# A change to a kernel

A Trainium2 kernel in raw Bass. Each change is traced through the code before it is run; then its result is given, and at the end why.

## The inputs

From the reference program:

~~~python
kernel_name = 'mk_adaln_d1_jaxref_r8_eb1c79'
~~~

The reference program's inputs, by name, type and shape:

~~~text
L0_attn_hidden_states: float32 [2, 512, 512]
L0_attn_Wq: float32 [4096, 512]
L0_attn_bq: float32 [4096]
L0_attn_Wk: float32 [1024, 512]
L0_attn_bk: float32 [1024]
L0_attn_Wv: float32 [1024, 512]
L0_attn_bv: float32 [1024]
L0_attn_Wo: float32 [512, 4096]
L0_attn_M: float32 [8, 128, 128]
L0_attn_z: float32 [8, 128]
L0_ffn_base_W: float32 [512, 512]
L0_ffn_base_b: float32 [512]
L0_ffn_router_W: float32 [15, 512]
L0_ffn_router_b: float32 [15]
L0_ffn_A: float32 [8, 16, 512]
L0_ffn_B: float32 [8, 512, 16]
L0_ffn_expert_map: int32 [15]
L0_c: float32 [2, 512]
L0_wmod: float32 [512, 3072]
~~~

## The kernel

This version passes the check below. Parts that the changes do not touch are left out, as marked.

~~~python
from contextlib import ExitStack
import concourse.bass as bass
from concourse import mybir
F32 = mybir.dt.float32
F32R = mybir.dt.float32r
I32 = mybir.dt.int32
ALU = mybir.AluOpType
ACT = mybir.ActivationFunctionType
AX = mybir.AxisListType
P = 128
B, S, HID = 2, 512, 512
HEADS, D = 8, 128
G = 4
KC = HID // P
TILES = B * S // P
TPB = TILES // B
UNITS = B * HEADS
E, R = 8, 16
NR = 2 * E - 1
ER = E * R
FW = HID + ER + NR + 1
FH = FW // 2
FB = HID - FH
EPS_DEN = 1e-6
EPS_LN = 1e-5
GATE_MIN = 0.25
# ... lines 27 to 35 stand in the diff
            return ctx.enter_context(nc.sbuf_tensor(name, shape, dt))
        def sem(name):
            return ctx.enter_context(nc.semaphore(name))
        x_sb = sb("x_sb", [P, TILES, HID])
        hn = sb("hn", [P, 2, HID])
        hfull = sb("hfull", [P, 2, HID])
        HT = sb("HT", [P, B, 2, KC, S], F32R)
        WQ = sb("WQ", [P, 2, HEADS, KC, D], F32R)
        sig, ql = [], []
        for b in range(B):
# ... lines 46 to 52 stand in the diff
        ident = sb("ident", [P, P])
        zcol = sb("zcol", [P, HEADS, 32])
        rfull = sb("rfull", [P, S])
        rrow = sb("rrow", [P, S], F32R)
        gates = sb("gates", [P, 2, B, HID])
        mrow = sb("mrow", [P, HID])
        et = sb("et", [P, 2, S])
        brow = sb("brow", [P, FW], F32R)
        pick = sb("pick", [P, HEADS], F32R)
        pick_b = sb("pick_b", [P, 2], F32R)
        msk = sb("msk", [P, 8])
# ... lines 64 to 68 left out
        mods = sb("mods", [P, 4, KC, B])
        stat = sb("stat", [P, TILES, 2, 6])
        mv = sb("mv", [P, 2, TILES, 2])
        rs = sb("rs", [P, 2, 6, TILES])
# ... lines 73 to 81 left out
        WQf = WQ[:, :, :, :, :].rearrange("p l h k d -> p (l h k d)")
        qhi = [HTf[:, 0, :].rearrange("p (h s) -> p h s", h=HEADS),
               WQf[:, 0:HEADS * S].rearrange("p (h s) -> p h s", h=HEADS)]
        h2 = HTf[:, 1, 0:2 * 2 * HID].rearrange("p (a l k t) -> p a l k t", a=2, l=2, k=KC)
        fhi = WQf[:, HEADS * S:HEADS * S + KC * FW].rearrange("p (k n) -> p k n", k=KC)
        flo3 = HTf[:, 1, 4 * HID:4 * HID + 3 * FW].rearrange("p (k n) -> p k n", k=3)
# ... lines 88 to 93 stand in the diff
        ps_main = [bank[0], bank[1]]
        ps_den = bank[2]
        ps_bc = [bank[3], bank[4]]
        ps_t = [bank[5], bank[6]]
        ps_h = bank[3:7]
        ps_mod = bank[7]
        ps_ffn = [[bank[5], bank[6]], [bank[3], bank[4]]]
        def mod_bank(i):
            return (ps_den if i == 1 else ps_mod)[:, :]
# ... lines 103 to 109 stand in the diff
        bias_in = sem("bias_in")
        const = sem("const")
        ec_ready, silu_ready = sem("ec_ready"), sem("silu_ready")
        setup = sem("setup")
        mask_ready, zcol_ready, brow_ready = sem("mask_ready"), sem("zcol_ready"), sem("brow_ready")
        mod_done, mrow_ready, modT_done, mods_ready = sem("mod_done"), sem("mrow_ready"), sem("modT_done"), sem("mods_ready")
# ... lines 116 to 126 stand in the diff
        fr_done, f_done, rmax_ready, rexp_ready, route, hw_ready = sem("fr_done"), sem("f_done"), sem("rmax_ready"), sem("rexp_ready"), sem("route"), sem("hw_ready")
        hwT_done, hwh_ready, hwl_ready, l_done = sem("hwT_done"), sem("hwh_ready"), sem("hwl_ready"), sem("l_done")
        fg_ready, res_ready, out_in = sem("fg_ready"), sem("res_ready"), sem("out_in")
        block = ctx.enter_context(nc.Block())
        item = {name: i for i, name in enumerate(ITEMS)}
        def slot(name):
            return item[name] % RING
# ... lines 134 to 136 left out
        def _(sp):
            def released(name):
                i = int(name[-1]) if name != "lb" else 0
                if name.startswith("mod"):
# ... lines 141 to 149 stand in the diff
            def load(name):
                n = item[name]
                if n >= RING:
                    released(ITEMS[n - RING])
                dst = ring[:, n % RING, :]
                i = int(name[-1]) if name != "lb" else 0
                if name.startswith("mod"):
                    src = wmod_d[MODS[i][1]]
                elif name.startswith("wq"):
                    src = wq_d[i]
                elif name.startswith("wo"):
                    src = wo_d[i]
                elif name.startswith("fw"):
                    dst = dst[:, 0:2 * FW].rearrange("p (k n) -> p k n", k=2)[:, :, 0:FW - 1]
# ... lines 164 to 169 stand in the diff
                sp.dma_start(x_sb[:, t, :], x_d[t]).then_inc(x_in[t], 16)
            load("mod0")
            load("mod1")
            load("wq0")
            sp.dma_start(bqs[:, 0, :], bq_d).then_inc(bq_in, 16)
            sp.dma_start(zin[:, :], z_d).then_inc(z_in, 16)
            for t in range(TPB, TILES):
                sp.dma_start(x_sb[:, t, :], x_d[t]).then_inc(x_in[t], 16)
            load("wq1")
            sp.dma_start(mT[:, :, :], m_d).then_inc(m_in, 16)
# ... lines 180 to 187 left out
        def _(pool):
            pool.memset(sct[:, :, :], 0.0).then_inc(const, 1)
            pool.memset(ident[:, :], 0.0).then_inc(const, 1)
# ... lines 191 to 194 left out
            pool.memset(braw, 0.0).then_inc(const, 1)
            pool.wait_ge(const, 5)
            for p in (0, 32):
# ... lines 198 to 224 stand in the diff
            pool.memset(flo1[:, FW - 1:FW].bitcast(F32), 0.0).then_inc(const, 1)
            for i in range(2):
                landed(pool, f"fw{i}")
                src = ring[:, slot(f"fw{i}"), 0:2 * FW].rearrange("p (k n) -> p k n", k=2)[:, :, 0:FW - 1]
# ... lines 229 to 246 stand in the diff
                                      scale=mods[:, 2 * layer + 1, k, b:b + 1])
            def ln1_chunk(n):
# ... lines 249 to 258 stand in the diff
                act.wait_ge(t_done, n + 1)
                act.wait_ge(mods_ready, 4)
                act.wait_ge(lo_ready, n - 1)
                if t >= 2:
                    act.wait_ge(f_done, t - 1)
# ... lines 264 to 270 stand in the diff
                act.wait_ge(q_done, u + 1)
                if u == 0:
                    act.wait_ge(bq_ready, 1)
# ... lines 274 to 276 left out
                act.activation(et[:, u % 2, :], ps_main[u % 2][:, :], ACT.Relu, bias=bqs[:, 2, h:h + 1], scale=-1.0).then_inc(neg_ready, 1)
                act.wait_ge(neg_ready, u + 1)
                act.activation(et[:, u % 2, :], et[:, u % 2, :], ACT.Exp, scale=-1.0).then_inc(e_ready, 1)
            def q_hi(n):
                b, h = divmod(n, HEADS)
                if h == 0:
                    act.wait_ge(q_done, HEADS * (b + 1))
                act.wait_ge(qn_ready, n + 1)
# ... lines 285 to 319 stand in the diff
                    t = s - 2
                    act.wait_ge(rmax_ready, t + 1)
# ... lines 322 to 324 left out
        def _(dve):
            steps = [0]
            def step(ins):
                steps[0] += 1
                ins.then_inc(setup, 1)
                dve.wait_ge(setup, steps[0])
# ... lines 331 to 335 left out
            def stats(n, layer, t):
                dve.bn_stats(stat[:, t, layer, :], x_sb[:, t, :]).then_inc(st_ready, 1)
                dve.wait_ge(st_ready, 2 * n + 1)
                dve.bn_aggr(mv[:, layer, t, :], stat[:, t, layer, :]).then_inc(st_ready, 1)
            def rsqrt(n, layer, lo, hi):
# ... lines 341 to 345 left out
                for i in range(3):
                    if hi - lo == 1:
                        step(dve.scalar_tensor_tensor(out=t, in0=y, scalar=hv, in1=y, op0=ALU.mult, op1=ALU.mult))
                    else:
                        step(dve.tensor_tensor(t, y, y, ALU.mult))
                        step(dve.tensor_tensor(t, t, hv, ALU.mult))
                    ins = dve.scalar_tensor_tensor(out=y, in0=t, scalar=1.5, in1=y, op0=ALU.add, op1=ALU.mult)
                    if i < 2:
                        step(ins)
# ... lines 355 to 367 stand in the diff
                dve.wait_ge(wqh_ready, h + 1)
                src = ring[:, slot(f"wq{h // 4}"), :].rearrange("p (h n) -> p h n", h=4)[:, h % 4, :]
                hi, lo = (WQ[:, l, h, :, :].rearrange("p k d -> p (k d)") for l in range(2))
# ... lines 371 to 377 stand in the diff
                else:
                    step(dve.tensor_reduce(dst, src, AX.X, ALU.add))
                    dve.tensor_scalar(dst, dst, 1.0, None, ALU.add).then_inc(mods_ready, 1)
            def gate_finish(n):
                dve.wait_ge(gate_done, n + 1)
# ... lines 383 to 389 stand in the diff
                                         op1=ALU.mult).then_inc(gate_ready, 1)
            def sig_q(u):
                b, h = divmod(u, HEADS)
                dve.wait_ge(e_ready, u + 1)
                dve.scalar_tensor_tensor(out=sig[b][:, h, :], in0=ps_main[u % 2][:, :], scalar=bqs[:, 1, h:h + 1],
                                         in1=et[:, u % 2, :], op0=ALU.add, op1=ALU.max).then_inc(sig_ready, 1)
            def recip(b, half):
                cols = slice(half * S // 2, (half + 1) * S // 2)
                dve.wait_ge(den_done, 2 * b + 2)
                step(dve.tensor_scalar(rfull[:, cols], ps_den[:, cols], EPS_DEN, None, ALU.add))
                step(dve.reciprocal(rfull[:, cols], rfull[:, cols]))
                if half == 1:
                    if b == 1:
                        dve.wait_ge(bc_done, HEADS)
                    step(dve.tensor_scalar(rrow[:, :], rfull[:, :], 1.0, None, ALU.mult))
                    dve.scalar_tensor_tensor(out=rrow[:, :], in0=rrow[:, :].bitcast(F32), scalar=msk[:, 0:1],
                                             in1=rfull[:, :], op0=ALU.mult, op1=ALU.add).then_inc(rrow_ready, 1)
            def q_norm(n):
                b, h = divmod(n, HEADS)
                dve.wait_ge(bc_done, n + 1)
# ... lines 410 to 424 stand in the diff
            dve.wait_ge(st_ready, 2 * TPB)
            rsqrt(0, 0, 0, TPB)
            for t in range(TPB):
                apply(t, 0, t)
            dve.wait_ge(const, 3)
            idq = ident[:, :].rearrange("p (j i) -> p j i", j=4)
            for a in range(2):
                step(dve.tensor_tensor(pick[:, 4 * a:4 * a + 4], idq[:, :, a], idq[:, :, a + 2], ALU.add))
            step(dve.tensor_reduce(msk[:, 2:3], idq[:, :, 2:4], AX.XY, ALU.add))
            step(dve.tensor_scalar(msk[:, 0:1], msk[:, 2:3], -1.0, None, ALU.mult))
            step(dve.tensor_scalar(msk[:, 1:2], ident[:, 32:33], -1.0, None, ALU.mult))
# ... lines 436 to 517 stand in the diff
                dve.tensor_tensor(et[:, 0, :], ps_main[t % 2][:, :], gates[:, 0, b, :], ALU.mult).then_inc(og_ready, 1)
                dve.wait_ge(og_ready, t + 1)
                dve.tensor_tensor(x_sb[:, t, :], et[:, 0, :], x_sb[:, t, :], ALU.add).then_inc(x2_ready, 1)
# ... lines 521 to 525 left out
            def route_weights(t):
# ... lines 527 to 538 left out
                dve.tensor_tensor(hw.rearrange("p (e r) -> p e r", e=E),
                                  ps_ffn[t % 2][1][:, FB:FB + ER].rearrange("p (e r) -> p e r", e=E),
                                  w8s.unsqueeze(2).broadcast_to([P, E, R]), ALU.mult).then_inc(hw_ready, 1)
            def hw_lo(t):
                dve.wait_ge(hwh_ready, t + 1)
                dve.tensor_tensor(hwT[:, 1, :], ps_mod[:, 0:P], hwT[:, 0, :].bitcast(F32), ALU.subtract).then_inc(hwl_ready, 1)
            def ffn_out(t):
                b = t // TPB
                dve.wait_ge(l_done, t + 1)
                dve.tensor_tensor(et[:, 1, 0:FH], ps_ffn[t % 2][0][:, 0:FH], gates[:, 1, b, 0:FH], ALU.mult).then_inc(fg_ready, 1)
                dve.tensor_tensor(et[:, 1, FH:HID], ps_ffn[t % 2][1][:, 0:FB], gates[:, 1, b, FH:HID], ALU.mult).then_inc(fg_ready, 1)
# ... lines 550 to 561 stand in the diff
                    dve.wait_ge(st_ready, 2 * (TILES + s + 1))
                if 0 <= s - 3 < TILES:
                    hw_lo(s - 3)
# ... lines 565 to 590 stand in the diff
                                    skip_group_check=True)
                ins.then_inc(mod_done, 1)
            def mod_transpose(i):
                pe.wait_ge(mrow_ready, i + 1)
                for k in range(KC):
                    ins = pe.transpose(mod_bank(i)[:, k * P:(k + 1) * P], mod_row(i)[:, k * P:(k + 1) * P], ident[:, :])
                ins.then_inc(modT_done, 1)
            def gate_rows(n, i):
                pe.wait_ge(mrow_ready, i + 1)
# ... lines 600 to 618 stand in the diff
                pe.wait_ge(hn_ready, TILES + t + 1)
# ... lines 620 to 633 stand in the diff
                for k in range(KC):
                    if h == 0:
                        pe.wait_ge(lo_ready, KC * b + k + 1)
                    for w, a in ((0, 0), (0, 1), (1, 0)):
                        ins = pe.matmul(ps_main[u % 2][:, :], WQ[:, w, h, k, :], HT[:, b, a, k, :],
                                        start=(n == 0), stop=(n == 3 * KC - 1))
                        n += 1
                ins.then_inc(q_done, 1)
            def den(b, a):
                pe.wait_ge(sig_ready, HEADS * b + 4 * a + 4)
# ... lines 644 to 650 stand in the diff
                    ins = pe.matmul(ps_den[32 * j:32 * j + 32, :], zcol[:, 4 * a + j, :], sig[b][:, 4 * a + j, :],
                                    start=(a == 0), stop=(a == 1), skip_group_check=True)
                ins.then_inc(den_done, 1)
            def spread(n):
                b, h = divmod(n, HEADS)
                if h == 0:
                    pe.wait_ge(rrow_ready, b + 1)
                if n >= 2:
                    pe.wait_ge(qn_ready, n - 1)
                pe.matmul(ps_bc[n % 2][:, :], pick[:, h:h + 1].broadcast_to([P, P]), rrow[:, :], start=True,
                          stop=True).then_inc(bc_done, 1)
            def fold(h):
# ... lines 663 to 672 stand in the diff
                if heads[0] == 0:
                    if t == 0:
                        pe.wait_ge(mwl_ready, HEADS)
# ... lines 676 to 687 stand in the diff
            def ffn(t):
                pe.wait_ge(lo_ready, TILES + t + 1)
                if t == 0:
                    pe.wait_ge(fwl_ready, KC)
                    pe.wait_ge(const, 8)
                if t == 1:
                    pe.wait_ge(qn_ready, UNITS)
# ... lines 695 to 698 left out
                for half in (1, 0):
                    dst = ps_ffn[t % 2][half][:, 0:FH]
                    cols = slice(half * FH, (half + 1) * FH)
                    pe.matmul(dst, pick_b[:, 0:1].broadcast_to([P, P]), brow[:, cols], start=True, stop=False)
                    for k in range(KC):
                        pe.matmul(dst, h2[:, t % 2, 0, k, :], fhi[:, k, cols], start=False, stop=False)
                        pe.matmul(dst, h2[:, t % 2, 0, k, :], flo(k)[:, cols], start=False, stop=False)
                        ins = pe.matmul(dst, h2[:, t % 2, 1, k, :], fhi[:, k, cols], start=False, stop=(k == KC - 1))
                    ins.then_inc(fr_done if half else f_done, 1)
# ... lines 708 to 714 stand in the diff
            def lora(t):
                pe.wait_ge(hwl_ready, t + 1)
                if t == 0:
                    pe.wait_ge(lbl_ready, 1)
                for dst, cols in ((ps_ffn[t % 2][0][:, 0:FH], slice(0, FH)), (ps_ffn[t % 2][1][:, 0:FB], slice(FH, HID))):
# ... lines 720 to 770 stand in the diff
                    ln2_transpose(s - 1)
                if 0 <= s - 3 < TILES:
# ... lines 773 to 812 left out
~~~

## The check

Each version is built for the chip and then run in the instruction-level simulator with its race detector on. The run must end, and the outputs must be finite and agree with the reference within bounds. A version can fail by a data race, a semaphore race, a deadlock, NaN or inf, wrong values, a read of memory that it has not written, or a refusal by the build. The simulator fills memory that was never written with NaN and refuses most reads of bytes that still belong to an earlier tile. The race detector takes semaphore waits and drains, with what follows from them, as order. Queue order serves between TensorE's matmuls and transposes, except in the row-tile case below; on another engine it does not order a compute instruction's write after an earlier compute instruction's read, whatever the distance. It also counts as data races, when nothing orders them, two engines on one PSUM bank and 32-partition quadrant, reads included; two matmuls from different row tiles of one tiling mode into one bank and quadrant; and two Pool instructions in which different Q7 cores both read or both write the same 16 partitions, the cores being counted from each operand's start partition. A wait on an engine's compute instruction covers its earlier compute instructions. Most reads of SBUF or PSUM bytes last written under another tensor's name are refused, padding included.

## Change 1, to the kernel above

~~~diff
--- before.py
+++ after.py
@@ -27,9 +27,11 @@
 SCALING = 2.0
 RING = 3
 SLOT = G * HID
-MODS = [("sa", 0), ("ca", 1), ("ga", 2), ("sb", 3), ("cb", 4), ("gb", 5)]
-ITEMS = ["mod0", "mod1", "wq0", "wq1", "mod2"] + [f"wo{h}" for h in range(HEADS)] \
-    + ["mod3", "mod4", "fw0", "fw1", "lb", "mod5"]
+MODS = [("sa", 0), ("ca", 1), ("ga", 2), ("gb", 5), ("sb", 3), ("cb", 4)]
+MOD_STEPS = {2: 2, 5: 3, 9: 4, 11: 5}
+FOLD_STEPS = {8: (0, 1), 9: (2,), 10: (3,), 11: (4,), 12: (5,), 13: (6,), 14: (7,)}
+ITEMS = ["mod0", "mod1", "wq0", "wq1", "mod2", "mod3", "wo0", "wo1", "wo2", "wo3", "mod4", "wo4", "wo5", "mod5",
+         "wo6", "wo7", "fw0", "fw1", "lb"]
 def build(nc, x_d, c_d, wmod_d, wq_d, bq_d, z_d, wo_d, m_d, fw_d, lb_d, bb_d, rb_d, map_d, out_d):
     with ExitStack() as ctx:
         def sb(name, shape, dt=F32):
@@ -46,7 +48,10 @@
             at = nc.sbuf_base
             sig.append(sb(f"sig{b}", [P, HEADS, S]))
             ql.append(nc.alloc_sbuf_tensor_at(f"ql{b}", [P, HEADS, S], F32R, offset=at))
-        MW = sb("MW", [P, 2, HEADS, HID], F32R)
+        MW_hi = sb("MW_hi", [P, HEADS, HID], F32R)
+        at = nc.sbuf_base
+        wosum = sb("wosum", [P, HEADS, HID])
+        MW = [MW_hi, nc.alloc_sbuf_tensor_at("MW_lo", [P, HEADS, HID], F32R, offset=at)]
         ring = sb("ring", [P, RING, SLOT])
         mT = sb("mT", [P, HEADS, D])
         lb_hi = sb("lb_hi", [P, HID], F32R)
@@ -88,6 +93,8 @@
         flo1 = WQf[:, HEADS * S + KC * FW:HEADS * S + (KC + 1) * FW]
         lbs = [lb_hi[:, :], WQf[:, HEADS * S + (KC + 1) * FW:HEADS * S + (KC + 1) * FW + HID]]
         braw = gates[:, 0, :, :].rearrange("p b n -> p (b n)")[:, 0:FW]
+        def ln_tile(n):
+            return et[:, n % 2, :] if n in (2, 3) else hn[:, n % 2, :]
         def flo(k):
             return flo3[:, k, :] if k < 3 else flo1
         bank = [ctx.enter_context(nc.psum_tensor(f"bank{i}", [P, 512], F32)) for i in range(8)]
@@ -103,7 +110,7 @@
         def mod_row(i):
             return (rfull if i == 1 else mrow)[:, :]
         def gate_bank(n):
-            return ps_den if n == 0 else ps_mod
+            return ps_mod if n % 2 else ps_den
         x_in = [sem(f"x_in{t}") for t in range(TILES)]
         ring_in = [sem(f"ring_in{s}") for s in range(RING)]
         c_in, z_in, bq_in, m_in, map_in = sem("c_in"), sem("z_in"), sem("bq_in"), sem("m_in"), sem("map_in")
@@ -116,11 +123,14 @@
         gate_done, gate_ready = sem("gate_done"), sem("gate_ready")
         gate_tmp = sem("gate_tmp")
         st_ready, newton = sem("st_ready"), sem("newton")
+        full_first = sem("full_first")
         hn_ready, t_done, full_ready, hi_ready, lo_ready = sem("hn_ready"), sem("t_done"), sem("full_ready"), sem("hi_ready"), sem("lo_ready")
-        wqh_ready, wql_ready = sem("wqh_ready"), sem("wql_ready")
+        wq_first = sem("wq_first")
+        wqh_ready, wql_ready, wql_pool = sem("wqh_ready"), sem("wql_ready"), sem("wql_pool")
         q_done, neg_ready, e_ready, bq_ready, sig_ready = sem("q_done"), sem("neg_ready"), sem("e_ready"), sem("bq_ready"), sem("sig_ready")
         den_done, r_ready, rrow_ready = sem("den_done"), sem("r_ready"), sem("rrow_ready")
-        bc_done, qn_ready, qh_act, qh_pool, ql_ready = sem("bc_done"), sem("qn_ready"), sem("qh_act"), sem("qh_pool"), sem("ql_ready")
+        bc_done, qn_ready, qh_act, qh_pool = sem("bc_done"), sem("qn_ready"), sem("qh_act"), sem("qh_pool")
+        ql_ready, ql_pool = sem("ql_ready"), sem("ql_pool")
         woa_ready, wos_ready, mw_done, mwh_ready, mwl_ready = sem("woa_ready"), sem("wos_ready"), sem("mw_done"), sem("mwh_ready"), sem("mwl_ready")
         fwh_ready, fwl_ready, lbh_ready, lbl_ready = sem("fwh_ready"), sem("fwl_ready"), sem("lbh_ready"), sem("lbl_ready")
         o_done, og_ready, x2_ready = sem("o_done"), sem("og_ready"), sem("x2_ready")
@@ -141,9 +151,9 @@
                     sp.wait_ge(mod_done, i + 1)
                 elif name.startswith("wq"):
                     sp.wait_ge(wqh_ready, 4 * i + 4)
-                    sp.wait_ge(wql_ready, 4 * i + 4)
+                    sp.wait_ge(wql_pool if i else wql_ready, HEADS // 2)
                 elif name.startswith("wo"):
-                    sp.wait_ge(mw_done, i + 1)
+                    sp.wait_ge(wos_ready, i + 1)
                 elif name.startswith("fw"):
                     sp.wait_ge(fwh_ready, i + 1)
                     sp.wait_ge(fwl_ready, 2 * i + 2)
@@ -164,6 +174,9 @@
                     src = fw_d[:, 2 * i:2 * i + 2, :]
                 else:
                     dst, src = dst[:, 0:HID], lb_d
+                if name == "wq0":
+                    sp.dma_start(dst[:, 0:KC * D], src[:, 0:KC * D]).then_inc(wq_first, 16)
+                    dst, src = dst[:, KC * D:SLOT], src[:, KC * D:SLOT]
                 sp.dma_start(dst, src).then_inc(ring_in[n % RING], 16)
             sp.dma_start(cin[:, :, :], c_d).then_inc(c_in, 16)
             for t in range(TPB):
@@ -198,27 +211,41 @@
                 pool.dma_start(braw[p:p + 1, 0:HID], bb_d).then_inc(bias_in, 16)
                 pool.dma_start(braw[p:p + 1, HID + ER:HID + ER + NR], rb_d).then_inc(bias_in, 16)
             def wq_hi(h):
-                if h % 4 == 0:
+                if h == 0:
+                    pool.wait_ge(wq_first, 16)
+                elif h in (1, 4):
                     landed(pool, f"wq{h // 4}")
                 src = ring[:, slot(f"wq{h // 4}"), :].rearrange("p (h n) -> p h n", h=4)[:, h % 4, :]
                 pool.tensor_scalar(WQ[:, 0, h, :, :].rearrange("p k d -> p (k d)"), src, 1.0, 1.0,
                                    ALU.mult, ALU.mult).then_inc(wqh_ready, 1)
-            def q_hi(n):
+            def wq_lo(h):
+                pool.wait_ge(wqh_ready, h + 1)
+                src = ring[:, slot(f"wq{h // 4}"), :].rearrange("p (h n) -> p h n", h=4)[:, h % 4, :]
+                hi, lo = (WQ[:, l, h, :, :].rearrange("p k d -> p (k d)") for l in range(2))
+                pool.tensor_tensor(lo, src, hi.bitcast(F32), ALU.subtract).then_inc(wql_pool, 1)
+            def q_split(n):
                 b, h = divmod(n, HEADS)
                 if h == 1:
                     pool.wait_ge(q_done, HEADS * (b + 1))
                 pool.wait_ge(qn_ready, n + 1)
                 pool.tensor_scalar(qhi[b][:, h, :], sig[b][:, h, :], 1.0, 1.0, ALU.mult, ALU.mult).then_inc(qh_pool, 1)
-            def wo_add(h):
+                pool.wait_ge(qh_pool, n // 2 + 1)
+                pool.tensor_tensor(ql[b][:, h, :], sig[b][:, h, :], qhi[b][:, h, :].bitcast(F32),
+                                   ALU.subtract).then_inc(ql_pool, 1)
+            def wo_sum(h):
                 landed(pool, f"wo{h}")
                 w = ring[:, slot(f"wo{h}"), :]
                 pool.tensor_tensor(w[:, 0:2 * HID], w[:, 0:2 * HID], w[:, 2 * HID:4 * HID], ALU.add).then_inc(woa_ready, 1)
+                pool.wait_ge(woa_ready, h + 1)
+                pool.tensor_tensor(wosum[:, h, :], w[:, 0:HID], w[:, HID:2 * HID], ALU.add).then_inc(wos_ready, 1)
             for h in range(HEADS):
                 wq_hi(h)
+                if h >= HEADS // 2:
+                    wq_lo(h)
             for h in range(HEADS):
-                wo_add(h)
+                wo_sum(h)
             for n in range(1, HEADS, 2):
-                q_hi(n)
+                q_split(n)
             pool.wait_ge(q_done, UNITS)
             pool.memset(fhi[:, :, FW - 1:FW].bitcast(F32), 0.0).then_inc(const, 1)
             pool.memset(flo3[:, :, FW - 1:FW].bitcast(F32), 0.0).then_inc(const, 1)
@@ -229,18 +256,25 @@
                 pool.tensor_scalar(fhi[:, 2 * i:2 * i + 2, 0:FW - 1], src, 1.0, 1.0, ALU.mult, ALU.mult).then_inc(fwh_ready, 1)
             landed(pool, "lb")
             pool.tensor_scalar(lbs[0], ring[:, slot("lb"), 0:HID], 1.0, 1.0, ALU.mult, ALU.mult).then_inc(lbh_ready, 1)
+            for k in range(KC):
+                pool.wait_ge(fwh_ready, k // 2 + 1)
+                raw = ring[:, slot(f"fw{k // 2}"), 0:2 * FW].rearrange("p (k n) -> p k n", k=2)[:, k % 2, 0:FW - 1]
+                pool.tensor_tensor(flo(k)[:, 0:FW - 1], raw, fhi[:, k, 0:FW - 1].bitcast(F32),
+                                   ALU.subtract).then_inc(fwl_ready, 1)
+            pool.wait_ge(lbh_ready, 1)
+            pool.tensor_tensor(lbs[1], ring[:, slot("lb"), 0:HID], lbs[0].bitcast(F32), ALU.subtract).then_inc(lbl_ready, 1)
             for n in range(HEADS + 1, UNITS, 2):
-                q_hi(n)
+                q_split(n)
         @block.scalar
         def _(act):
             act.wait_ge(c_in, 16)
             act.activation(ce[:, 0, :, :], cin[:, :, :], ACT.Exp, scale=-1.0).then_inc(ec_ready, 1)
             def mod_evac(i):
                 act.wait_ge(mod_done, i + 1)
-                if i in (2, 4, 5):
-                    act.wait_ge(modT_done, {2: 1, 4: 3, 5: 4}[i])
-                if i == 3:
-                    act.wait_ge(gate_done, B)
+                if i in (2, 5):
+                    act.wait_ge(modT_done, {2: 1, 5: 3}[i])
+                if i in (3, 4):
+                    act.wait_ge(gate_done, {3: B, 4: 2 * B}[i])
                 act.activation(mod_row(i), mod_bank(i), ACT.Copy).then_inc(mrow_ready, 1)
             def modulate(n, layer, b, k, dst, src):
                 return act.activation(dst, src, ACT.Identity, bias=mods[:, 2 * layer, k, b:b + 1],
@@ -249,10 +283,13 @@
                 b, k = divmod(n, KC)
                 act.wait_ge(t_done, TPB * (b + 1))
                 act.wait_ge(mods_ready, 2)
+                if n == 0:
+                    modulate(n, 0, b, k, HT[:, b, 0, k, :], ps_h[k][:, :]).then_inc(hi_ready, 1)
+                    return
                 if n >= 2:
                     act.wait_ge(lo_ready, n - 1)
                 modulate(n, 0, b, k, hfull[:, n % 2, :], ps_h[k][:, :]).then_inc(full_ready, 1)
-                act.wait_ge(full_ready, n + 1)
+                act.wait_ge(full_ready, n)
                 act.activation(HT[:, b, 0, k, :], hfull[:, n % 2, :], ACT.Copy).then_inc(hi_ready, 1)
             def ln2_tile(t):
                 n = TILES + t
@@ -264,7 +301,7 @@
                 for k in range(KC):
                     ins = modulate(n, 1, t // TPB, k, hfull[:, n % 2, k * P:(k + 1) * P], ps_den[:, k * P:(k + 1) * P])
                 ins.then_inc(full_ready, 1)
-                act.wait_ge(full_ready, n + 1)
+                act.wait_ge(full_ready, n)
                 act.activation(h2[:, t % 2, 0, :, :].rearrange("p k t -> p (k t)"), hfull[:, n % 2, :],
                                ACT.Copy).then_inc(hi_ready, 1)
             def exp_q(u):
@@ -285,35 +322,33 @@
                 act.activation(qhi[b][:, h, :], sig[b][:, h, :], ACT.Copy).then_inc(qh_act, 1)
             def mw_hi(h):
                 act.wait_ge(mw_done, h + 1)
-                act.activation(MW[:, 0, h, :], ps_t[h % 2][:, :], ACT.Copy).then_inc(mwh_ready, 1)
+                act.activation(MW[0][:, h, :], ps_t[h % 2][:, :], ACT.Copy).then_inc(mwh_ready, 1)
             mod_evac(0)
             mod_evac(1)
             for n in range(KC):
                 ln1_chunk(n)
             for u in range(UNITS):
-                if u == 3:
-                    mod_evac(2)
-                if 6 <= u < 14:
-                    mw_hi(u - 6)
-                if u in (13, 15):
-                    mod_evac(3 + (u - 13) // 2)
+                if u in MOD_STEPS:
+                    mod_evac(MOD_STEPS[u])
+                for h in FOLD_STEPS.get(u - 1, ()):
+                    mw_hi(h)
                 exp_q(u)
-                if u in (2, 3):
-                    ln1_chunk(2 * u)
-                    ln1_chunk(2 * u + 1)
-                if u >= 12:
-                    q_hi(2 * (u - 12))
+                if u == 5:
+                    ln1_chunk(KC)
+                if 5 <= u < 8:
+                    ln1_chunk(u)
+                if 11 <= u < 15:
+                    q_hi(2 * (u - 11))
             for s in range(TILES + 3):
-                if s in (1, 2):
-                    q_hi(4 + 4 * s)
-                    q_hi(6 + 4 * s)
+                if s in (1, 2, 3):
+                    q_hi(6 + 2 * s)
+                if s == 3:
+                    q_hi(14)
                 if 0 <= s - 3 < TILES:
                     act.wait_ge(hwT_done, s - 2)
                     if s - 3 >= 1:
                         act.wait_ge(l_done, s - 3)
                     act.activation(hwT[:, 0, :], ps_mod[:, 0:P], ACT.Copy).then_inc(hwh_ready, 1)
-                if s == 1:
-                    mod_evac(5)
                 if 0 <= s - 1 < TILES:
                     ln2_tile(s - 1)
                 if 0 <= s - 2 < TILES:
@@ -355,13 +390,18 @@
                 ins.then_inc(newton, 1)
                 dve.wait_ge(newton, n + 1)
             def apply(n, layer, t):
-                if n >= 2:
+                if n >= TPB:
                     dve.wait_ge(t_done, n - 1)
-                dve.tensor_scalar(hn[:, n % 2, :], x_sb[:, t, :], mv[:, layer, t, 0:1], rs[:, layer, 2, t:t + 1],
+                dve.tensor_scalar(ln_tile(n), x_sb[:, t, :], mv[:, layer, t, 0:1], rs[:, layer, 2, t:t + 1],
                                   ALU.subtract, ALU.mult).then_inc(hn_ready, 1)
             def split_lo(n, dst):
                 dve.wait_ge(hi_ready, n + 1)
                 dve.tensor_tensor(dst[1], hfull[:, n % 2, :], dst[0].bitcast(F32), ALU.subtract).then_inc(lo_ready, 1)
+            def ln1_full_first():
+                dve.wait_ge(hi_ready, 1)
+                dve.tensor_scalar(hfull[:, 0, :], ps_h[0][:, :], mods[:, 1, 0, 0:1], mods[:, 0, 0, 0:1],
+                                  ALU.mult, ALU.add).then_inc(full_first, 1)
+                dve.wait_ge(full_first, 1)
             def ln1_lo(n):
                 split_lo(n, [HT[:, n // KC, l, n % KC, :] for l in range(2)])
             def wq_lo(h):
@@ -371,7 +411,7 @@
                 dve.tensor_tensor(lo, src, hi.bitcast(F32), ALU.subtract).then_inc(wql_ready, 1)
             def mod_finish(i, n):
                 dve.wait_ge(modT_done, n + 1)
-                src = mod_bank([0, 1, 3, 4][i]).rearrange("p (k q r) -> p k r q", k=KC, q=4)[:, :, 0:B, :]
+                src = mod_bank([0, 1, 4, 5][i]).rearrange("p (k q r) -> p k r q", k=KC, q=4)[:, :, 0:B, :]
                 dst = mods[:, i, :, :]
                 if i % 2 == 0:
                     dve.tensor_reduce(dst, src, AX.X, ALU.add).then_inc(mods_ready, 1)
@@ -383,7 +423,7 @@
                 src = gate_bank(n)
                 g, b = divmod(n, 2)
                 dst = gates[:, g, b, :]
-                tmp = et[:, 1, :] if g else rfull[:, :]
+                tmp = rfull[:, :]
                 step(dve.tensor_scalar(dst, src[:, :], 0.0, 0.5, ALU.is_ge, ALU.subtract))
                 step(dve.scalar_tensor_tensor(out=tmp, in0=src[:, :], scalar=4.0, in1=dst, op0=ALU.mult, op1=ALU.mult))
                 dve.scalar_tensor_tensor(out=dst, in0=tmp, scalar=2.0 * GATE_MIN, in1=dst, op0=ALU.max,
@@ -410,15 +450,11 @@
                 dve.tensor_tensor(sig[b][:, h, :], sig[b][:, h, :], ps_bc[n % 2][:, :], ALU.mult).then_inc(qn_ready, 1)
             def q_lo(n):
                 b, h = divmod(n, HEADS)
-                dve.wait_ge(qh_pool if h % 2 else qh_act, n // 2 + 1)
+                dve.wait_ge(qh_act, n // 2 + 1)
                 dve.tensor_tensor(ql[b][:, h, :], sig[b][:, h, :], qhi[b][:, h, :].bitcast(F32), ALU.subtract).then_inc(ql_ready, 1)
-            def wo_sum(h):
-                dve.wait_ge(woa_ready, h + 1)
-                w = ring[:, slot(f"wo{h}"), :]
-                dve.tensor_tensor(w[:, 0:HID], w[:, 0:HID], w[:, HID:2 * HID], ALU.add).then_inc(wos_ready, 1)
             def mw_lo(h):
                 dve.wait_ge(mwh_ready, h + 1)
-                dve.tensor_tensor(MW[:, 1, h, :], ps_t[h % 2][:, :], MW[:, 0, h, :].bitcast(F32), ALU.subtract).then_inc(mwl_ready, 1)
+                dve.tensor_tensor(MW[1][:, h, :], ps_t[h % 2][:, :], MW[0][:, h, :].bitcast(F32), ALU.subtract).then_inc(mwl_ready, 1)
             for t in range(TPB):
                 dve.wait_ge(x_in[t], 16)
                 stats(t, 0, t)
@@ -436,82 +472,71 @@
             for b in range(B):
                 step(dve.tensor_reduce(msk[:, 4 + b:5 + b], idq[:, :, b], AX.X, ALU.add))
             dve.tensor_tensor(pick_b[:, 0:1], ident[:, 0:1], ident[:, 32:33], ALU.add).then_inc(mask_ready, 1)
+            wq_lo(0)
             mod_finish(0, 0)
             mod_finish(1, 1)
-            wq_lo(0)
-            for n in range(KC):
-                ln1_lo(n)
+            dve.wait_ge(mods_ready, 2)
+            ln1_full_first()
+            ln1_lo(0)
+            ln1_lo(1)
             wq_lo(1)
+            ln1_lo(2)
+            ln1_lo(3)
+            wq_lo(2)
+            wq_lo(3)
             dve.wait_ge(bq_in, 16)
             step(dve.tensor_scalar(bqs[:, 1, :], bqs[:, 0, :], 1.0, None, ALU.add))
             dve.tensor_scalar(bqs[:, 2, :], bqs[:, 0, :], -1.0, None, ALU.mult).then_inc(bq_ready, 1)
-            for t in range(TPB, TILES):
-                dve.wait_ge(x_in[t], 16)
-                stats(t, 0, t)
-            wq_lo(2)
             for u in range(UNITS):
-                if u == 0:
+                for h in FOLD_STEPS.get(u - 1, ()):
+                    mw_lo(h)
+                if u in (10, 12):
+                    mod_finish(u // 2 - 3, u // 2 - 3)
+                if u in (9, 10):
+                    recip(0, u - 9)
+                if u in (0, 1):
+                    for t in (TPB + 2 * u, TPB + 2 * u + 1):
+                        dve.wait_ge(x_in[t], 16)
+                        stats(t, 0, t)
+                if u == 2:
                     dve.wait_ge(st_ready, 2 * TILES)
                     rsqrt(1, 0, TPB, TILES)
-                    apply(4, 0, 4)
-                    apply(5, 0, 5)
+                if u in (3, 4):
+                    apply(2 * u - 2, 0, 2 * u - 2)
+                    apply(2 * u - 1, 0, 2 * u - 1)
+                if u in (6, 7):
+                    gate_finish(u - 4)
+                if 11 <= u < 15:
+                    q_norm(2 * (u - 11))
+                    q_norm(2 * (u - 11) + 1)
+                if 12 <= u:
+                    q_lo(2 * (u - 12))
+                sig_q(u)
                 if u == 1:
-                    apply(6, 0, 6)
-                    apply(7, 0, 7)
-                if u in (4, 5):
-                    gate_finish(u - 4)
-                if 5 <= u < 13:
-                    wo_sum(u - 5)
-                if u == 14:
-                    mod_finish(2, 2)
-                if u >= 12:
-                    q_norm(2 * (u - 12))
-                    q_norm(2 * (u - 12) + 1)
-                sig_q(u)
-                if u == 0:
-                    wq_lo(3)
-                if u in (1, 2):
-                    wq_lo(2 + 2 * u)
-                    wq_lo(3 + 2 * u)
+                    dve.wait_ge(bias_in, 64)
+                    step(dve.tensor_scalar(brow[:, :], braw, 1.0, None, ALU.mult))
+                    dve.scalar_tensor_tensor(out=brow[:, :], in0=brow[:, :].bitcast(F32), scalar=msk[:, 1:2], in1=braw,
+                                             op0=ALU.mult, op1=ALU.add).then_inc(brow_ready, 1)
+                    dve.wait_ge(brow_ready, 1)
                 if u == 2:
                     dve.wait_ge(z_in, 16)
                     dve.wait_ge(const, 4)
                     for a in range(2):
                         dve.tensor_copy(zcol[:, 4 * a:4 * a + 4, a::2],
                                         zin[:, 4 * a:4 * a + 4].unsqueeze(2).broadcast_to([P, 4, 16])).then_inc(zcol_ready, 1)
-                    dve.wait_ge(bias_in, 64)
-                    step(dve.tensor_scalar(brow[:, :], braw, 1.0, None, ALU.mult))
-                    dve.scalar_tensor_tensor(out=brow[:, :], in0=brow[:, :].bitcast(F32), scalar=msk[:, 1:2], in1=braw,
-                                             op0=ALU.mult, op1=ALU.add).then_inc(brow_ready, 1)
-                    dve.wait_ge(brow_ready, 1)
-                if u in (2, 3):
-                    ln1_lo(2 * u)
-                    ln1_lo(2 * u + 1)
-                if u == 7:
+                if u in (3, 4):
+                    gate_finish(u - 3)
+                if u == 5:
+                    ln1_lo(KC)
+                if 5 <= u < 8:
+                    ln1_lo(u)
+                if u == 8:
                     dve.wait_ge(map_in, 16)
                     step(dve.tensor_copy(mapf[:, :], mapi[:, :]))
                     for e in range(E):
                         step(dve.tensor_scalar(oneh[:, e, :], mapf[:, :], float(e), None, ALU.is_equal))
-                if u in (9, 10):
-                    recip(0, u - 9)
-                if 6 <= u < 14:
-                    mw_lo(u - 6)
-                if u >= 13:
-                    q_lo(2 * (u - 13))
-                    q_lo(2 * (u - 13) + 1)
-            q_lo(6)
-            q_lo(7)
-            mod_finish(3, 3)
             recip(1, 0)
             recip(1, 1)
-            for i in range(2):
-                dve.wait_ge(fwh_ready, i + 1)
-                raw = ring[:, slot(f"fw{i}"), 0:2 * FW].rearrange("p (k n) -> p k n", k=2)
-                for k in range(2 * i, 2 * i + 2):
-                    dve.tensor_tensor(flo(k)[:, 0:FW - 1], raw[:, k % 2, 0:FW - 1], fhi[:, k, 0:FW - 1].bitcast(F32),
-                                      ALU.subtract).then_inc(fwl_ready, 1)
-            dve.wait_ge(lbh_ready, 1)
-            dve.tensor_tensor(lbs[1], ring[:, slot("lb"), 0:HID], lbs[0].bitcast(F32), ALU.subtract).then_inc(lbl_ready, 1)
             def attn_out(t):
                 b = t // TPB
                 dve.wait_ge(o_done, t + 1)
@@ -550,12 +575,9 @@
                 dve.wait_ge(fg_ready, 2 * t + 2)
                 dve.tensor_tensor(x_sb[:, t, :], et[:, 1, :], x_sb[:, t, :], ALU.add).then_inc(res_ready, 1)
             for s in range(TILES + 3):
-                if s in (1, 2):
-                    for n in (4 + 4 * s, 6 + 4 * s):
-                        q_norm(n)
-                        q_norm(n + 1)
-                        q_lo(n)
-                        q_lo(n + 1)
+                if s == 3:
+                    q_norm(14)
+                    q_norm(15)
                 if s < TILES:
                     attn_out(s)
                     stats(TILES + s, 1, s)
@@ -565,26 +587,31 @@
                 if s < TILES:
                     rsqrt(2 + s, 1, s, s + 1)
                     apply(TILES + s, 1, s)
+                if s < 3:
+                    q_norm(8 + 2 * s)
+                    q_norm(9 + 2 * s)
                 if 0 <= s - 1 < TILES:
                     split_lo(TILES + s - 1, [h2[:, (s - 1) % 2, l, :, :].rearrange("p k t -> p (k t)") for l in range(2)])
+                if s in (1, 2, 3):
+                    q_lo(6 + 2 * s)
+                if s == 3:
+                    q_lo(14)
                 if 0 <= s - 2 < TILES:
                     route_max(s - 2)
                 if 0 <= s - 3 < TILES:
                     ffn_out(s - 3)
                 if 0 <= s - 2 < TILES:
                     route_weights(s - 2)
-                if s in (1, 2):
-                    gate_finish(s + 1)
         @block.tensor
         def _(pe):
             def mod_rows(i):
                 landed(pe, f"mod{i}")
                 if i == 0:
                     pe.wait_ge(silu_ready, 1)
-                if i in (2, 4, 5):
-                    pe.wait_ge(mods_ready, {2: 1, 4: 3, 5: 4}[i])
-                if i == 3:
-                    pe.wait_ge(gate_ready, B)
+                if i in (2, 5):
+                    pe.wait_ge(mods_ready, {2: 1, 5: 3}[i])
+                if i in (3, 4):
+                    pe.wait_ge(gate_ready, {3: B, 4: 2 * B}[i])
                 w = ring[:, slot(f"mod{i}"), :].rearrange("p (k n) -> p k n", k=KC)
                 for k in range(KC):
                     ins = pe.matmul(mod_bank(i)[32 * k:32 * k + 32, :], sct[:, k, :], w[:, k, :], start=True, stop=True,
@@ -600,19 +627,18 @@
                 if n == 0:
                     pe.wait_ge(mask_ready, 1)
                     pe.wait_ge(mods_ready, 2)
-                if n == 3:
-                    pe.wait_ge(gate_ready, 3)
                 b = n % 2
                 pe.matmul(gate_bank(n)[:, :], msk[:, 4 + b:5 + b].broadcast_to([P, P]), mrow[:, :], start=True,
                           stop=True).then_inc(gate_done, 1)
             def ln1_transpose(t):
                 pe.wait_ge(hn_ready, t + 1)
                 if t >= TPB:
-                    pe.wait_ge(full_ready, KC)
+                    pe.wait_ge(full_first, 1)
+                    pe.wait_ge(full_ready, KC - 1)
                 if t == 0:
                     pe.wait_ge(const, 3)
                 for k in range(KC):
-                    ins = pe.transpose(ps_h[k][:, (t % TPB) * P:(t % TPB + 1) * P], hn[:, t % 2, k * P:(k + 1) * P],
+                    ins = pe.transpose(ps_h[k][:, (t % TPB) * P:(t % TPB + 1) * P], ln_tile(t)[:, k * P:(k + 1) * P],
                                        ident[:, :])
                 ins.then_inc(t_done, 1)
             def ln2_transpose(t):
@@ -620,14 +646,16 @@
                 if t == 0:
                     pe.wait_ge(rrow_ready, 2)
                 else:
-                    pe.wait_ge(full_ready, TILES + t)
+                    pe.wait_ge(full_ready, TILES + t - 1)
                 for k in range(KC):
-                    ins = pe.transpose(ps_den[:, k * P:(k + 1) * P], hn[:, t % 2, k * P:(k + 1) * P], ident[:, :])
+                    ins = pe.transpose(ps_den[:, k * P:(k + 1) * P], ln_tile(TILES + t)[:, k * P:(k + 1) * P], ident[:, :])
                 ins.then_inc(t_done, 1)
             def query(u):
                 b, h = divmod(u, HEADS)
-                if b == 0:
+                if u < HEADS // 2:
                     pe.wait_ge(wql_ready, h + 1)
+                elif u < HEADS:
+                    pe.wait_ge(wql_pool, h - HEADS // 2 + 1)
                 if u >= 2:
                     pe.wait_ge(sig_ready, u - 1)
                 n = 0
@@ -644,7 +672,7 @@
                 if a == 0:
                     if b == 0:
                         pe.wait_ge(zcol_ready, 2)
-                        pe.wait_ge(gate_ready, 1)
+                        pe.wait_ge(gate_ready, 3)
                     else:
                         pe.wait_ge(rrow_ready, 1)
                 for j in range(4):
@@ -663,10 +691,10 @@
                 pe.wait_ge(wos_ready, h + 1)
                 if h == 0:
                     pe.wait_ge(m_in, 16)
-                    pe.wait_ge(full_ready, TILES)
+                    pe.wait_ge(full_ready, TILES - 1)
                 if h >= 2:
                     pe.wait_ge(mwl_ready, h - 1)
-                pe.matmul(ps_t[h % 2][:, :], mT[:, h, :], ring[:, slot(f"wo{h}"), 0:HID], start=True,
+                pe.matmul(ps_t[h % 2][:, :], mT[:, h, :], wosum[:, h, :], start=True,
                           stop=True).then_inc(mw_done, 1)
             def project(t, heads):
                 b, tt = divmod(t, TPB)
@@ -676,12 +704,13 @@
                         pe.wait_ge(sig_ready, UNITS)
                     if t >= 2:
                         pe.wait_ge(og_ready, t - 1)
-                    pe.wait_ge(ql_ready, HEADS * (b + 1))
+                    pe.wait_ge(ql_ready, HEADS // 2 * (b + 1))
+                    pe.wait_ge(ql_pool, HEADS // 2 * (b + 1))
                 cols = slice(tt * P, (tt + 1) * P)
                 for h in heads:
                     for a, w in ((0, 0), (0, 1), (1, 0)):
                         lhs = (qhi if a == 0 else ql)[b][:, h, cols]
-                        ins = pe.matmul(ps_main[t % 2][:, :], lhs, MW[:, w, h, :],
+                        ins = pe.matmul(ps_main[t % 2][:, :], lhs, MW[w][:, h, :],
                                         start=(h == 0 and a == 0 and w == 0), stop=(h == HEADS - 1 and a == 1))
                 if heads[-1] == HEADS - 1:
                     ins.then_inc(o_done, 1)
@@ -708,7 +737,7 @@
             def hw_transpose(t):
                 pe.wait_ge(hw_ready, t + 1)
                 if t == 0:
-                    pe.wait_ge(gate_ready, 2 * B)
+                    pe.wait_ge(mods_ready, 4)
                 else:
                     pe.wait_ge(hwl_ready, t)
                 pe.transpose(ps_mod[:, 0:P], hw, ident[:, :]).then_inc(hwT_done, 1)
@@ -720,51 +749,46 @@
                     for a, w in ((0, 0), (0, 1), (1, 0)):
                         ins = pe.matmul(dst, hwT[:, a, :], lbs[w][:, cols], start=False, stop=True, skip_group_check=True)
                 ins.then_inc(l_done, 1)
+            mod_rows(0)
             for t in range(TPB):
                 ln1_transpose(t)
-            mod_rows(0)
             mod_rows(1)
             mod_transpose(0)
             mod_transpose(1)
             for u in range(UNITS):
                 query(u)
-                if u < 2:
-                    ln1_transpose(TPB + 2 * u)
-                    ln1_transpose(TPB + 2 * u + 1)
-                if u == 2:
-                    mod_rows(2)
-                if u == 3:
-                    gate_rows(0, 2)
-                    gate_rows(1, 2)
-                if 5 <= u < 13:
-                    fold(u - 5)
-                if u in (5, 8):
-                    den(0, (u - 5) // 3)
-                if 11 <= u < 15:
-                    spread(2 * (u - 11))
-                    spread(2 * (u - 11) + 1)
-                if u in (12, 14):
-                    mod_rows(3 + (u - 12) // 2)
+                if u in (2, 5):
+                    gate_rows(u // 3 * 2, u // 3 + 2)
+                    gate_rows(u // 3 * 2 + 1, u // 3 + 2)
+                if u + 1 in MOD_STEPS:
+                    mod_rows(MOD_STEPS[u + 1])
+                if u in (3, 4):
+                    ln1_transpose(2 * u - 2)
+                    ln1_transpose(2 * u - 1)
+                if u == 8:
+                    den(0, 0)
+                    den(0, 1)
+                for h in FOLD_STEPS.get(u, ()):
+                    fold(h)
+                if 10 <= u < 14:
+                    spread(2 * (u - 10))
+                    spread(2 * (u - 10) + 1)
+                if u in (9, 11):
+                    mod_transpose(u // 2)
                 if u == 13:
-                    mod_transpose(3)
                     den(1, 0)
-            mod_transpose(4)
             den(1, 1)
             first, last = range(0, HEADS // 2), range(HEADS // 2, HEADS)
             for s in range(TILES + 3):
                 if s < TILES:
                     project(s, first)
-                    if s in (1, 2):
-                        spread(6 + 4 * s)
-                        spread(7 + 4 * s)
+                    if s == 3:
+                        spread(14)
+                        spread(15)
                     project(s, last)
-                    if s < 2:
-                        spread(8 + 4 * s)
-                        spread(9 + 4 * s)
-                if s == 0:
-                    mod_rows(5)
-                if s in (1, 2):
-                    gate_rows(s + 1, 5)
+                    if s < 3:
+                        spread(8 + 2 * s)
+                        spread(9 + 2 * s)
                 if s == TILES:
                     ffn(s - 2)
                 if 0 <= s - 1 < TILES:
~~~

### Trace

1. Hunks in order:
- MODS/ITEMS reordered; MOD_STEPS and FOLD_STEPS added.
- MW split into MW_hi and MW_lo, the latter at wosum's bytes.
- ln_tile puts LN tiles 2 and 3 in et; gate_bank alternates bank2/bank7.
- Semaphores full_first, wq_first, wql_pool, ql_pool added.
- SP release waits changed; wq0 loaded in two DMAs.
- Pool takes wq lo for heads 4-7, odd-head ql, wo sums, fw lo and lb lo.
- ACT chunk 0 writes HT directly; full_ready counts drop by one.
- DVE gains ln1_full_first; gate tmp becomes rfull; all schedules move.
- PE waits and order change to match.

2. Ring. Items: 0 mod0, 1 mod1, 2 wq0, 3 wq1, 4 mod2, 5 mod3, 6-9 wo0-3, 10 mod4, 11 wo4, 12 wo5, 13 mod5, 14 wo6, 15 wo7, 16 fw0, 17 fw1, 18 lb. Item 5 (slot 2) waits wqh_ready 4 and wql_ready 4. Item 6 waits wqh_ready 8 and wql_pool 4. Item 10 waits wos_ready 2 for wo1. Item 13 waits mod_done 5. Item 16 waits mod_done 6. Each is the last reader of its slot, because wo slots are now read only by Pool's sums. The calls of the later loads are left out.

3. wq0 halves. Could head 0 be read early, or slot 2 be overwritten under a DMA? `pool.wait_ge(wq_first, 16)` guards columns 0:512, and `h in (1, 4)` calls landed before the rest. Each semaphore has its own DMA, and mod3's load follows wqh_ready 4, so no partial count mixes.

4. wosum/MW_lo. Both are [P, 8, 512] of 4-byte elements (wosum F32, MW_lo F32R), 16 KiB; with MW_hi the total equals the old 32 KiB. MW_lo head h is written after mwh_ready h+1, which ACT gives after mw_done h+1, the fold that read wosum head h. MW_lo is read only after mwl_ready 8. The name last written is the name read.

5. LN1 tiles. Tiles 0,1 use hn, 2,3 use et, 4.. use hn. apply(4) needs tile 0 transposed and waits t_done 3; apply(6) waits t_done 5, tile 4; apply(8) waits 7, tile 6. Does exp_q(0) overwrite et[:, 0] under the transpose? It waits q_done 1, and PE issued the transposes before query(0), so they are covered.

6. Chunk 0. ACT reads bank3, writes HT, hi_ready 1. DVE waits `hi_ready, 1`, so the two bank3 reads do not meet, then writes hfull[:, 0, :] and waits full_first. mods_ready 2 is waited on first. ACT chunk 2 rewrites hfull 0 after lo_ready 1. PE's transpose 4 into bank3 waits full_first 1 and full_ready 3 (chunks 1-3). Bias is mods 0 and scale mods 1, the same as modulate.

7. full_ready arithmetic. Chunk n gives count n; chunk 7 gives 7. LN2 tile 0 (n=8) gives 8 and waits 8. ln2_transpose(1) waits TILES+1-1 = 8, tile 0 evacuated. fold(0) waits 7. These agree.

8. Modulation and gates. PE: mod_rows(2) at u=1, gate_rows 0,1 at u=2, mod_rows(3) at u=4, gate_rows 2,3 at u=5, mod_rows(4) at u=8, mod_transpose(4) at u=9, mod_rows(5) at u=10, mod_transpose(5) at u=11. Bank7: mod_rows(2) waits mods_ready 1; gate 1 waits mrow_ready 3; mod_rows(3) waits gate_ready 2; gate 3 waits mrow_ready 4; mod_rows(4) waits gate_ready 4; mod_rows(5) waits mods_ready 3. Bank2: gate 0 waits mods_ready 2; gate 2 comes after gate_ready 2; den waits gate_ready 3. mrow: ACT evac 3 waits gate_done 2, evac 4 waits gate_done 4, evac 5 waits modT_done 3. mod_finish reads modulations 0,1,4,5, which hold sa, ca, sb, cb; mod3 holds gb for g=1.

9. rfull and braw. gate tmp rfull was mod 1's row, read by mod_transpose(1) before gate_rows(0), so gate_done 1 covers it. A second gate's write to rfull follows a step wait that covers the earlier read. gates[:, 0] holds braw; brow is built at u=1 with a brow_ready wait, and gate_finish(0) comes at u=3.

10. Is there a cycle in the u loop? u=4: PE mod_rows(3) needs gate_ready 2, given after sig_q(4), which needs only query(4). Transposes 6,7 need apply at DVE u=4, already earlier. u=5-7: ACT chunks 4-7 need t_done 8, lo_ready up to 6, with DVE ln1_lo in step. u=8: den and folds 0,1. u=9: DVE mw_lo(0),(1) need ACT mw_hi after evac 4, whose mod_rows(4) is at PE u=8. u=10: mod_finish(2) needs mod_transpose(4) at PE u=9; recip gives rrow_ready 1; spread(0) follows. u=11: q_norm(0),(1) meet bc_done 1,2; spread(3) needs qn_ready 2. fold(h) at u=h+7 needs mw_lo(h-2) at u=h+6. No cycle appears.

11. q split. ql shares sig's bytes. Pool waits qn_ready, writes qhi, waits qh_pool n//2+1, then writes ql; the heads are odd only. DVE writes even heads after qh_act. Both counts reach 4, then 8, as project waits. qhi[1] over WQ level 0 and fw parts over WQ level 1 and HT batch 1 follow q_done 16.

12. Tail. PE s=0..2 spreads 8+2s and 9+2s; DVE q_norms them after apply(8+s). spread(10) needs qn_ready 9, given at s=0. s=3: spreads 14,15 sit between the project halves; DVE runs q_norm 14,15 before attn_out(3); ACT q_hi(14) needs qn_ready 15. ffn(1) waits qn_ready 16 before banks 3,4. ACT q_hi(8) at s=1 precedes ln2_tile(0), and needs nothing later. project(4) finds ql_ready 8 and ql_pool 8.

13. Pool's fw/lb lo. fwh_ready k//2+1 guards each raw and hi read, and lbh_ready guards lb. No item reuses those slots. ffn waits fwl_ready 4 and lora lbl_ready 1. Operands are all SBUF, as the Trainium skill's PSUM page requires of GpSimd. hw_transpose into bank7 now waits mods_ready 4, the last bank7 reader.

14. Every changed semaphore keeps a single incrementing source. The riskiest new access is DVE's read of bank3 in ln1_full_first, closed by `dve.wait_ge(hi_ready, 1)` and PE's `full_first` wait. No fault is found in the printed lines; the forecast is a pass, with the unseen load order as residual risk.

Verdict before the run: it passes the check (chance of passing: 86 in 100).

### Result

The version passed the check.

## Why change 1 passed

A near version failed with a data race:

~~~text
PsumBankConflict: PSUM bank conflict (core 0): DVE READ(bank3) and the earlier Activation READ(bank3) both use PSUM bank 3, partitions 0-31, and nothing orders them: the earlier instruction is Activation instruction #4 and engine DVE is only synchronized with Activation instructions through #3.
Prior Instruction I-253 : ACT Activation wait:S[mods_ready]>=2 out=[dt.float32r@HT_set:[[8192, 128], [1, 512]]] in=[dt.float32@bank3_set:[[512, 128], [1, 512]], dt.float32@mods_set:[[32, 128], [1, 1]], dt.float32@mods_set+8:[[32, 128], [1, 1]], 0] func=ActivationFunctionType.Identity  update:S[hi_ready]++1
[cut]
~~~

From that version to this one (the hunks that bear on the fault; 3 others are left out):

~~~diff
--- before.py
+++ after.py
@@ -124,4 +124,5 @@
         gate_tmp = sem("gate_tmp")
         st_ready, newton = sem("st_ready"), sem("newton")
+        full_first = sem("full_first")
         hn_ready, t_done, full_ready, hi_ready, lo_ready = sem("hn_ready"), sem("t_done"), sem("full_ready"), sem("hi_ready"), sem("lo_ready")
         wq_first = sem("wq_first")
@@ -283,10 +284,11 @@
                 act.wait_ge(t_done, TPB * (b + 1))
                 act.wait_ge(mods_ready, 2)
-                if n < 2:
+                if n == 0:
                     modulate(n, 0, b, k, HT[:, b, 0, k, :], ps_h[k][:, :]).then_inc(hi_ready, 1)
                     return
-                act.wait_ge(lo_ready, n - 1)
+                if n >= 2:
+                    act.wait_ge(lo_ready, n - 1)
                 modulate(n, 0, b, k, hfull[:, n % 2, :], ps_h[k][:, :]).then_inc(full_ready, 1)
-                act.wait_ge(full_ready, n + 1)
+                act.wait_ge(full_ready, n)
                 act.activation(HT[:, b, 0, k, :], hfull[:, n % 2, :], ACT.Copy).then_inc(hi_ready, 1)
             def ln2_tile(t):
@@ -396,9 +398,9 @@
                 dve.wait_ge(hi_ready, n + 1)
                 dve.tensor_tensor(dst[1], hfull[:, n % 2, :], dst[0].bitcast(F32), ALU.subtract).then_inc(lo_ready, 1)
-            def ln1_full(n):
-                dve.wait_ge(t_done, TPB)
-                dve.tensor_scalar(hfull[:, n, :], ps_h[n][:, :], mods[:, 1, n, 0:1], mods[:, 0, n, 0:1],
-                                  ALU.mult, ALU.add).then_inc(full_ready, 1)
-                dve.wait_ge(full_ready, n + 1)
+            def ln1_full_first():
+                dve.wait_ge(hi_ready, 1)
+                dve.tensor_scalar(hfull[:, 0, :], ps_h[0][:, :], mods[:, 1, 0, 0:1], mods[:, 0, 0, 0:1],
+                                  ALU.mult, ALU.add).then_inc(full_first, 1)
+                dve.wait_ge(full_first, 1)
             def ln1_lo(n):
                 split_lo(n, [HT[:, n // KC, l, n % KC, :] for l in range(2)])
@@ -475,9 +477,9 @@
             mod_finish(1, 1)
             dve.wait_ge(mods_ready, 2)
-            for n in range(2):
-                ln1_full(n)
-                ln1_lo(n)
+            ln1_full_first()
+            ln1_lo(0)
+            ln1_lo(1)
+            wq_lo(1)
             ln1_lo(2)
-            wq_lo(1)
             ln1_lo(3)
             wq_lo(2)
@@ -632,5 +634,6 @@
                 pe.wait_ge(hn_ready, t + 1)
                 if t >= TPB:
-                    pe.wait_ge(full_ready, KC)
+                    pe.wait_ge(full_first, 1)
+                    pe.wait_ge(full_ready, KC - 1)
                 if t == 0:
                     pe.wait_ge(const, 3)
~~~

Chunk 0 is the delicate place. ScalarE reads bank3 in `modulate(n, 0, b, k, HT[:, b, 0, k, :], ps_h[k][:, :]).then_inc(hi_ready, 1)`, and VectorE reads the same bank for the full-precision copy. `dve.wait_ge(hi_ready, 1)` at the head of `ln1_full_first` orders the second read after the first.

In the near version `ln1_full` waited on `dve.wait_ge(t_done, TPB)`, which orders only the transposes. The message names both reads of bank3, partitions 0-31. It says DVE knew Activation only through #3, while the earlier read is #4, the instruction that waits for `mods_ready` 2 and raises `hi_ready`. By the printed order, #1 is the first Exp, #2 and #3 are `mod_evac(0)` and `mod_evac(1)`, and #4 is chunk 0.

The deciding rule is the check's: two engines on one bank and quadrant, reads included. The Trainium skill's PSUM page reports the ScalarE-read with VectorE-read pairing as a measured collision on trn2.

PE's later transpose into bank3 waits `full_first` 1 for VectorE's read and `full_ready` `KC - 1` for ScalarE's. Chunk 1 now stays on ScalarE alone, so bank4 has no such pair. The `full_ready` counts match: chunks 1 to 7 give 7, LN2 tile 0 gives 8.

The trace in hindsight. The forecast was right, by the real cause: step 6 closed the bank3 reads and step 14 named them as the riskiest access. Two statements in step 10 are false, and neither alters the result. "fold(h) at u=h+7 needs mw_lo(h-2) at u=h+6" fails at the start: fold(0) runs at u=8, and fold(2) at u=9 needs mw_lo(0), which DVE issues at u=9, not 8; it precedes `sig_q(9)`, so no cycle forms. "needs only query(4)" is also wrong: `sig_q(4)` waits `e_ready` 5, from ScalarE's `exp_q(4)`. The pass settles the doubt over the left-out load calls, on which the ring order of step 2 rested, for the simulator only; the chip was not run.

To carry over. When a change makes a second engine read a PSUM bank that another engine already reads, check for a wait from which the first reader's completion follows, since a wait on the write that both read does not order the two reads.
